# A change to a kernel

A Trainium2 kernel in raw Bass. Each change is traced through the code before it is run; then its result is given, and at the end why.

## The inputs

The reference program's inputs, by name, type and shape:

~~~text
x: float32 [8, 256, 128]
ctx_1024: float32 [8, 1601, 128]
mask_SxS2_fk0: float32 [256, 1601]
g_xattn: float32 [1]
g_ffn: float32 [1]
L0_xattn_Wq: float32 [128, 128]
L0_xattn_bq: float32 [128]
L0_xattn_Wk: float32 [128, 128]
L0_xattn_bk: float32 [128]
L0_xattn_Wv: float32 [128, 128]
L0_xattn_bv: float32 [128]
L0_xattn_Wo: float32 [128, 128]
L0_xattn_bo: float32 [128]
L0_ffn_W_fc: float32 [512, 128]
L0_ffn_b_fc: float32 [512]
L0_ffn_A_fc: float32 [16, 128]
L0_ffn_B_fc: float32 [512, 16]
L0_ffn_W_proj: float32 [128, 512]
L0_ffn_b_proj: float32 [128]
L0_ffn_A_proj: float32 [16, 512]
L0_ffn_B_proj: float32 [128, 16]
~~~

## The kernel

This version passes the check below. Parts that the changes do not touch are left out, as marked.

~~~python
import concourse.bass as bass
from concourse import mybir
from contextlib import ExitStack
def flamingo_block(nc, io):
    fp32, bf16, i32 = mybir.dt.float32, mybir.dt.bfloat16, mybir.dt.int32
    ALU = mybir.AluOpType
    ACT = mybir.ActivationFunctionType
    AX = mybir.AxisListType
    B, S, D = io["x"].shape
    KEYS = io["ctx_1024"].shape[1]
    F = io["L0_ffn_W_fc"].shape[0]
    RANK = io["L0_ffn_A_fc"].shape[0]
    P = 128
    NH, HD = 16, D // 16
    HG = 4
    G = NH // HG
    QT = S // P
    KT = -(-KEYS // P)
    TAIL = KEYS - (KT - 1) * P
    BANK = 512
    HALF = (KEYS + 1) // 2
# ... lines 22 to 27 stand in the diff
    KR = XR + TR
    FC = F // P
    TOK = B * S
    QSCALE = float(HD) ** -0.5
    BIG = 3.0e38
# ... lines 33 to 36 left out
    CHUNKS = 2 * QT * HG
# ... lines 38 to 42 left out
    def key_rows(t):
        return P if t < KT - 1 else TAIL
# ... lines 45 to 49 left out
    with ExitStack() as ctx:
        def sb(name, shape, dt):
            return ctx.enter_context(nc.sbuf_tensor(name, shape, dt))
        def sem(name):
            return ctx.enter_context(nc.semaphore(name))
        ps = ctx.enter_context(nc.psum_tensor("ps", [P, 8, BANK], fp32))
        def bank(n):
            return ps[:, n, :]
        k_op = sb("k_op", [P, G * HG * KEYS], bf16)
        q_ops = sb("q_ops", [P, 2, G * HG * S], bf16)
        q1_op = q_ops[:, 0, :].rearrange("p (g h s) -> p g h s", g=G, h=HG)
        q2_op = q_ops[:, 1, :].rearrange("p (g s) -> p g s", g=G)
        v_in = sb("v_in", [P, KT, D], fp32)
        v_op = sb("v_op", [P, G, KT, HG, 32], fp32)
        mask_q = sb("mask_q", [P, QT, KEYS], fp32)
        maskT = sb("maskT", [P, KT, PARTS, S], bf16)
        x_all = sb("x_all", [P, QT + B * QT, D], fp32)
        x_sb = x_all[:, QT:, :]
        work = sb("work", [P, B * G * S], fp32)
        pt = sb("pt", [P, 4, HG * S], fp32)
# ... lines 70 to 76 stand in the diff
        identb = sb("identb", [P, P], bf16)
        ones_m = sb("ones_m", [P, P], bf16)
        ones_f = sb("ones_f", [PARTS, P], fp32)
        gates = sb("gates", [P, 2], fp32)
        tgates = sb("tgates", [P, 2], fp32)
        stat = sb("stat", [P, 2], fp32)
        stat_m = sb("stat_m", [P, 1], fp32)
        flag_t = sb("flag_t", [1, 1], fp32)
        rng = sb("rng", [P, 4], fp32)
# ... lines 86 to 95 left out
        mx_part = sb("mx_part", [P, 2, HG * QT, 2], fp32)
        mx_neg = sb("mx_neg", [P, 2, HG * QT], fp32)
        mx_res = sb("mx_res", [P, 2, HG * QT], fp32)
        mx_bf = sb("mx_bf", [P, 2, HG * QT, PARTS], bf16)
# ... lines 100 to 107 left out
        kv_k = k_op[:, :].rearrange("p (g h k) -> p g h k", g=G, h=HG)
        off = 2 * HG * KEYS
        k_pool = k_op[:, off:off + 2 * PARTS * KEYS].rearrange("p (b a k) -> p b a k", b=2, a=PARTS)
        v_flat = v_op[:, :, :, :, :].rearrange("p g t h c -> p (g t h c)")
        v_out = v_flat[:, 0:2 * KT * D].rearrange("p (b t d) -> p b t d", b=2, t=KT)
        k_res = v_flat[:, 2 * KT * D:2 * KT * D + KEYS]
        ot_flat = work[:, :]
        ctx_in = ot_flat[:, 0:2 * KT * D].rearrange("p (b t d) -> p b t d", b=2, t=KT)
        ctxT = ot_flat[:, 2 * KT * D:2 * KT * D + 2 * KEYS].rearrange("p (b k) -> p b k", b=2)
        pt_flat = pt[:, :, :].rearrange("p n s -> p (n s)")
        k_full = pt_flat[:, 0:2 * KEYS].rearrange("p (b k) -> p b k", b=2)
# ... lines 119 to 121 left out
        q_bf = k_op[:, 0:PARTS * TOK].rearrange("p (a s) -> p a s", a=PARTS)
        q_full = k_op[:, PARTS * TOK:(PARTS + 2) * TOK].bitcast(fp32)
        mT_full = q_ops[:, :, :].rearrange("p a s -> p (a s)")[:, 0:2 * KT * S].bitcast(fp32)
        mask0 = v_in[:, :, :].rearrange("p t d -> p (t d)")[:, 0:KEYS]
# ... lines 126 to 132 stand in the diff
        x_nT = v_flat[:, 2 * QT * D:4 * QT * D].rearrange("p (b s) -> p b s", b=2)
        x_nS = v_flat[:, 4 * QT * D:6 * QT * D].rearrange("p (b t d) -> p b t d", b=2, t=QT)
        hT = pt_flat[:, 0:2 * FC * S].rearrange("p (b c s) -> p b c s", b=2, c=FC)
        o_raw = work[:, 0:2 * S].rearrange("p (b s) -> p b s", b=2)
        o_q = work[:, 2 * S:2 * S + QT * D].rearrange("p (t d) -> p t d", t=QT)
        w0 = 2 * S + QT * D
        oT = work[:, w0:w0 + S]
        w0 = w0 + S
# ... lines 141 to 148 left out
        blT_pj = sb("blT_pj", [RANK, D], fp32)
        o_inv = sb("o_inv", [P, QT, HG], fp32)
        inv_s = sb("inv_s", [P, 4], fp32)
        a_fc = sb("a_fc", [RANK, D], fp32)
# ... lines 153 to 159 stand in the diff
        proj_loaded = sem("proj_loaded")
        mask_loaded = sem("mask_loaded")
        ffn_loaded = sem("ffn_loaded")
        wo_loaded = sem("wo_loaded")
# ... lines 164 to 170 left out
        xn_ready = sem("xn_ready")
        xnT_ps = sem("xnT_ps")
        xnT_sb = sem("xnT_sb")
        q_ps = sem("q_ps")
# ... lines 175 to 180 stand in the diff
        differ_ready = sem("differ_ready")
        q_ops_set = sem("q_ops_set")
        slot_set = sem("slot_set")
        centred = sem("centred")
# ... lines 185 to 187 left out
        m0_split = sem("m0_split")
# ... lines 189 to 191 left out
        flag_part = sem("flag_part")
# ... lines 193 to 210 left out
        v_stored = [sem(f"v_stored{p}") for p in range(2)]
        ctxT_ps = sem("ctxT_ps")
        ctxT_sb = sem("ctxT_sb")
        k_ps = sem("k_ps")
        k_ev = sem("k_ev")
        v_ps = sem("v_ps")
        v_ev = sem("v_ev")
        k_split = sem("k_split")
        kq_loaded = [sem(f"kq_loaded{g}") for g in range(G)]
# ... lines 220 to 232 left out
        inv_ready = sem("inv_ready")
        o_norm = sem("o_norm")
        oT_ps = sem("oT_ps")
        oT_ready = sem("oT_ready")
# ... lines 237 to 242 stand in the diff
        xn2_ready = sem("xn2_ready")
        work_set = sem("work_set")
        stage_ready = sem("stage_ready")
        xT2_ps = sem("xT2_ps")
        xT2_sb = sem("xT2_sb")
        h_ps = sem("h_ps")
        h_sb = sem("h_sb")
        out_ps = sem("out_ps")
        out_ready = sem("out_ready")
# ... lines 252 to 258 stand in the diff
                return CHUNKS * (n + 2 * LEAD) // (2 * KT)
            return range(pos(half), pos(half + 1))
        def tiles(ap, n_):
            return ap[:, QT * n_:QT * (n_ + 1), :] if isinstance(n_, int) else ap[:, bass.ds(QT * n_, QT), :]
        FIRST = CHUNKS * 2 * LEAD // (2 * KT)
        @block.sync
        def _(sp):
            sp.dma_start(x_sb[:, :, :], io["x"].rearrange("b (t p) d -> p (b t) d", p=P)).then_inc(x_loaded, 16)
            for n, w in enumerate(("Wq", "Wk", "Wv")):
# ... lines 268 to 274 stand in the diff
                full = (KT - 1) * P
                sp.dma_start(ctx_in[:, p, 0:KT - 1, :],
                             io["ctx_1024"][b, 0:full, :].rearrange("(t p) d -> p t d", p=P)).then_inc(ctx_loaded[p], 16)
                sp.dma_start(ctx_in[0:TAIL, p, KT - 1, :], io["ctx_1024"][b, full:KEYS, :]).then_inc(ctx_loaded[p], 16)
            def leave(b, p):
                settled(sp, v_ev, TT * (b + 1) + 2)
                sp.dma_start(v_scr[b, 0:KT - 1, :, :].rearrange("t p d -> p t d"), v_out[:, p, 0:KT - 1, :]).then_inc(v_stored[p], 16)
                sp.dma_start(v_scr[b, KT - 1, 0:TAIL, :], v_out[0:TAIL, p, KT - 1, :]).then_inc(v_stored[p], 16)
                settled(sp, k_split, TT * (b + 1) + 8)
                for a in range(PARTS):
                    sp.dma_start(k_scr[b, :, a, :, :], k_pool[:, p, a, :]).then_inc(k_stored[p], 16)
            load_ctx(0, 0)
            sp.dma_start(w_o[:, :], io["L0_xattn_Wo"]).then_inc(wo_loaded, 16)
            sp.dma_start(bo_all[:, :], io["L0_xattn_bo"].rearrange("(a d) -> a d", a=1).to_broadcast([P, D])).then_inc(wo_loaded, 16)
            load_ctx(1, 1)
            sp.wait_ge(consts, 4)
            sp.wait_ge(m0_split, 1)
            for a in range(PARTS):
# ... lines 293 to 304 stand in the diff
                    settled(sp, ctxT_ps, TT * (2 * i + p + 1))
                    load_ctx(2 * i + p + 2, p)
# ... lines 307 to 323 stand in the diff
            sp.wait_ge(ext_flag, 1)
            sp.wait_ge(q_ops_set, 1)
            sp.wait_ge(slot_set, 1)
# ... lines 327 to 336 stand in the diff
                sp.wait_ge(k_stored[p], 48 * (B // 2 + 1))
                sp.wait_ge(v_stored[p], 32 * (B // 2 + 1))
# ... lines 339 to 345 stand in the diff
            with sp.Fori(1, B) as i:
                for g in range(G):
                    if g == 2:
# ... lines 349 to 351 left out
                    load_unit(i, g)
            def store_out(b, p):
                sp.dma_start(io["out"][b].rearrange("(t p) d -> p t d", p=P), out_sb[:, p, :, :]).then_inc(out_stored[p], 16)
            with sp.Fori(0, B // 2) as i:
# ... lines 356 to 361 left out
        def _(pool):
            n = [0]
            def link(ins):
                n[0] += 1
                ins.then_inc(pool_chain, 1)
                pool.wait_ge(pool_chain, n[0])
            nc.gpsimd.memset(half_neg[:, :], -0.5)
            link(nc.gpsimd.memset(ident[:, :], 0.0))
            link(nc.gpsimd.affine_select(out=ident[:, :], in_=ident[:, :], compare_op=ALU.not_equal, fill=1.0,
                                         base=0, pattern=[[-1, P]], channel_multiplier=1))
            nc.gpsimd.tensor_copy(identb[:, :], ident[:, :]).then_inc(consts, 1)
            link(nc.gpsimd.memset(ones_m[:, :], 0.0))
            nc.gpsimd.memset(ones_m[0:PARTS, :], 1.0).then_inc(consts, 1)
            nc.gpsimd.memset(ones_f[:, :], 1.0).then_inc(consts, 1)
            nc.gpsimd.memset(ext_sb[:, :], 1.0).then_inc(consts, 1)
            nc.gpsimd.memset(x_all[:, 0:QT, :], 0.0).then_inc(work_set, 1)
            pool.wait_ge(ln_ready, 1)
            link(nc.gpsimd.tensor_scalar(ln_var[:, :], ln_var[:, :], 1.0 / D, EPS, ALU.mult, ALU.add))
# ... lines 380 to 405 stand in the diff
            for t0, t1, rows in MT:
                nc.gpsimd.tensor_tensor(maskT[0:rows, t0:t1, 2, :], mT(t0, t1, rows), maskT[0:rows, t0:t1, 1, :], ALU.subtract).then_inc(mT_split, 1)
            pool.wait_ge(mT_split, 4)
            link(nc.gpsimd.memset(q_ops[:, :, :].bitcast(fp32), 0.0))
            nc.gpsimd.memset(q2_op[0:XR, :, :], 1.0).then_inc(q_ops_set, 1)
            for p in range(2):
                pool.wait_ge(v_stored[p], 32 * (B // 2 + 1))
            pool.wait_ge(k_split, TT * B + 8)
            link(nc.gpsimd.memset(v_op[:, :, :, :, :], 0.0))
            nc.gpsimd.memset(v_op[:, :, :, :, HD:HD + 1], 1.0).then_inc(v_op_set, 1)
            nc.gpsimd.memset(work[:, 0:2 * S + QT * D], 1.0).then_inc(work_set, 1)
# ... lines 417 to 421 left out
            def spread_v(b, g):
                src = v_in[:, :, HD * HG * g:HD * HG * (g + 1)].rearrange("p t (h d) -> p t h d", h=HG)
                nc.gpsimd.tensor_copy(v_op[:, g, 0:KT - 1, :, 0:HD], src[:, 0:KT - 1])
                nc.gpsimd.tensor_copy(v_op[0:TAIL, g, KT - 1, :, 0:HD], src[0:TAIL, KT - 1]).then_inc(v_op_ready, 1)
            def split_max(u, par):
# ... lines 427 to 429 left out
                nc.gpsimd.tensor_tensor(mx_res[:, par, :], mx_neg[:, par, :], mx_bf[:, par, :, 0], ALU.subtract).then_inc(mx_split, 1)
# ... lines 431 to 433 left out
                nc.gpsimd.tensor_tensor(mx_bf[:, par, :, 2], mx_res[:, par, :], mx_bf[:, par, :, 1], ALU.subtract).then_inc(mx_split, 1)
            def rstd(n_):
                settled(pool, var2, n_ + 1)
                nc.gpsimd.tensor_scalar(l_var[:, :], l_sum[:, :], 1.0 / D, EPS, ALU.mult, ALU.add).then_inc(rstd2, 1)
# ... lines 438 to 440 left out
                nc.gpsimd.tensor_tensor(xm, xm, b_pj[:, :].unsqueeze(1).to_broadcast([P, QT, D]), ALU.add).then_inc(x_out, 1)
# ... lines 442 to 456 left out
            with pool.Fori(0, B - 1) as i:
# ... lines 458 to 463 left out
        def _(act):
            act.dma_start(gates[:, 0:1], io["g_xattn"].rearrange("(a d) -> a d", a=1).to_broadcast([P, 1])).then_inc(ffn_loaded, 16)
            act.dma_start(gates[:, 1:2], io["g_ffn"].rearrange("(a d) -> a d", a=1).to_broadcast([P, 1])).then_inc(ffn_loaded, 16)
            act.dma_start(a_fc[:, :], io["L0_ffn_A_fc"]).then_inc(ffn_loaded, 16)
            act.dma_start(bl_fc[:, :, :], io["L0_ffn_B_fc"].rearrange("(c p) r -> p c r", p=P)).then_inc(ffn_loaded, 16)
            act.dma_start(bl_pj[:, :], io["L0_ffn_B_proj"]).then_inc(ffn_loaded, 16)
            act.dma_start(b_fc[:, :], io["L0_ffn_b_fc"].rearrange("(c p) -> p c", p=P),
                          allow_slow_non_contiguous=True).then_inc(ffn_loaded, 16)
            act.dma_start(b_pj[:, :], io["L0_ffn_b_proj"].rearrange("(a d) -> a d", a=1).to_broadcast([P, D])).then_inc(ffn_loaded, 16)
            act.wait_ge(ffn_loaded, 112)
            act.activation(tgates[:, :], gates[:, :], ACT.Tanh).then_inc(tanh_ready, 1)
            for t in range(KT):
                r = key_rows(t)
                act.wait_ge(mT_ps, t + 1)
                act.activation(mT_full[0:r, t * S:(t + 1) * S], bank(6 + t % 2)[0:r, 0:S], ACT.Copy).then_inc(mT_sb, 1)
            for c in range(4):
                act.wait_ge(xnT_ps, c + 1)
                act.activation(xnT[:, c * BANK:(c + 1) * BANK], bank(c), ACT.Copy).then_inc(xnT_sb, 1)
            act.wait_ge(proj_loaded, 96)
            nc.scalar.mul(b_qk[:, 2:3], b_qk[:, 0:1], QSCALE).then_inc(act_chain, 1)
            act.wait_ge(act_chain, 1)
            for c in range(4):
# ... lines 486 to 488 left out
                act.activation(q_bf[:, 0, cs], bank(4 + c), ACT.Identity, bias=b_qk[:, 2:3], scale=QSCALE).then_inc(q_ev, 1)
            act.wait_ge(ext_in, 48)
            act.wait_ge(xn_ready, 1)
            def pair(i):
                for p in range(2):
                    b = 2 * i + p
                    def take_ctx(c):
                        m = TT * b + c
                        lo, hi = CH[c]
                        act.wait_ge(v_ps, m + 1)
                        act.wait_ge(ctxT_ps, m + 1)
                        act.activation(ctxT[:, p, lo:hi], bank(c % 2)[:, 0:hi - lo], ACT.Copy).then_inc(ctxT_sb, 1)
                    def take_k(c):
                        m = TT * b + c
                        lo, hi = CH[c]
                        act.wait_ge(k_split, m + 1)
# ... lines 505 to 517 stand in the diff
            for t0, t1, rows in ((0, KT - 1, P), (KT - 1, KT, TAIL)):
                act.activation(maskT[0:rows, t0:t1, 1, :], mT_full[0:rows, t0 * S:t1 * S].rearrange("p (t s) -> p t s", s=S),
                               ACT.Copy).then_inc(mT_mid, 1)
            with act.Fori(B // 4, B // 2) as i:
                pair(i)
            def take_max(u, g):
                act.wait_ge(mxT_ps, u + 1)
                act.activation(q2_op[0:PARTS, g, :], bank(6 + g % 2)[:, :].bitcast(bf16)[0:PARTS, :], ACT.Copy).then_inc(mxT_sb, 1)
            def unit(i, g, last):
                for t in range(KT):
                    step = KT * (G * i + g) + t
                    r = key_rows(t)
                    slot = (KT * g + t) % 4
                    for h in range(2):
# ... lines 532 to 534 left out
                        act.activation(pt[0:r, slot, h * BANK:(h + 1) * BANK], bank(4 + h)[0:r, :], ACT.Exp).then_inc(exp_done, 1)
# ... lines 536 to 538 left out
            with act.Fori(0, B - 1) as i:
# ... lines 540 to 544 left out
            with act.Fori(0, B // 2) as i:
                for p in range(2):
                    for c in range(FC):
                        if c % 2 == 0:
                            act.wait_ge(h_ps, FC // 2 * (2 * i + p) + c // 2 + 1)
                        act.activation(hT[:, p, c, :], bank(2 * p + c // 2)[:, (c % 2) * S:(c % 2 + 1) * S], ACT.Gelu,
                                       bias=b_fc[:, c:c + 1]).then_inc(h_sb, 1)
        @block.vector
        def _(dve):
            n = [0]
            def link(ins):
                n[0] += 1
                ins.then_inc(dve_chain, 1)
                dve.wait_ge(dve_chain, n[0])
            for s_, d_ in ((ctxT_sb, 2), (k_ev, 2), (v_ps, 8), (v_ev, 2), (k_split, 8), (pv_done, 4), (o_done, 4),
                           (k_stored[0], 48), (k_stored[1], 48), (v_stored[0], 32), (v_stored[1], 32), (out_stored[0], 16), (out_stored[1], 16),
                           (o_norm, 1), (out_ready, 1)):
                dve.sem_inc(s_, d_)
            def bc(ap):
                return ap.unsqueeze(2).to_broadcast([P, B * QT, D])
            dve.wait_ge(x_loaded, 16)
            link(nc.vector.reduce_sum(ln_sum[:, :], x_sb[:, :, :], AX.X))
            link(nc.vector.tensor_scalar(ln_mean[:, :], ln_sum[:, :], 1.0 / D, None, ALU.mult))
            link(nc.vector.tensor_tensor(qn[:, :, :], x_sb[:, :, :], bc(ln_mean[:, :]), ALU.subtract))
            link(nc.vector.tensor_tensor(qsq[:, :, :], qn[:, :, :], qn[:, :, :], ALU.mult))
            nc.vector.reduce_sum(ln_var[:, :], qsq[:, :, :], AX.X).then_inc(ln_ready, 1)
            dve.wait_ge(mask_loaded, 32)
# ... lines 572 to 578 stand in the diff
            nc.vector.tensor_tensor(m0_parts[0:1, 2 * KEYS:3 * KEYS], m0_res[0:1, :], m0_parts[0:1, KEYS:2 * KEYS], ALU.subtract).then_inc(m0_split, 1)
            link(nc.vector.reduce_max(rng[:, 2:3], mask0[:, :], AX.X))
            link(nc.vector.tensor_scalar(rng[:, 3:4], rng[:, 2:3], PLAIN_TOP, None, ALU.is_gt))
            link(nc.vector.tensor_scalar(rng[:, 2:3], rng[:, 2:3], -PLAIN_TOP, None, ALU.is_lt))
            dve.wait_ge(mT_sb, KT)
# ... lines 584 to 604 stand in the diff
                        dve.wait_ge(k_ev, m + 1 + 2)
                        nc.vector.tensor_tensor(k_res[:, lo:hi], k_full[:, p, lo:hi], k_pool[:, p, 0, lo:hi], ALU.subtract).then_inc(ksub, 1)
                        dve.wait_ge(ksub, 2 * m + 1)
# ... lines 608 to 629 stand in the diff
                lo = half * HALF
                width = min(HALF, KEYS - lo)
                pos = CHUNKS * u + c
                two = ps[:, 2 * half:2 * half + 2, :].rearrange("p a n -> p (a n)")
                settled(dve, s1_ready, pos + 1)
                nc.vector.tensor_tensor_reduce(out=two[:, 0:width], in0=two[:, 0:width],
                                               in1=mask_q[:, qh % QT, lo:lo + width], scale=1.0, scalar=-3.4e38,
                                               op0=ALU.add, op1=ALU.max,
                                               accum_out=mx_part[:, g % 2, qh, half:half + 1]).then_inc(s1_done, 1)
                if c == CHUNKS - 1:
                    dve.wait_ge(s1_done, pos + 1)
                    nc.vector.tensor_reduce(mx_neg[:, g % 2, :], mx_part[:, g % 2, :, :], AX.X, ALU.max,
                                            negate=True).then_inc(mx_ready, 1)
            def normalise(u, slot):
                turned = bank(6 + slot % 2)[:, S:2 * S].rearrange("p (t j r) -> p t j r", t=QT, j=HG)
                dve.wait_ge(o_norm, u + 1)
                settled(dve, o_turned, u + 1)
                nc.vector.reciprocal(o_inv[:, :, :], turned[:, :, :, HD]).then_inc(inv_ready, 1)
                dve.wait_ge(inv_ready, u + 1)
                nc.vector.tensor_tensor(o_q[:, :, HG * HD * slot:HG * HD * (slot + 1)].rearrange("p t (j d) -> p t j d", j=HG),
                                        turned[:, :, :, 0:HD], o_inv[:, :, :].unsqueeze(3).to_broadcast([P, QT, HG, HD]),
                                        ALU.mult).then_inc(o_norm, 1)
            def take_oT(n_):
                dve.wait_ge(oT_ps, n_ + 1)
                nc.vector.tensor_copy(oT, bank(7)[:, 0:S]).then_inc(oT_ready, 1)
            def take_y(n_):
                dve.wait_ge(y_ps, n_ + 1)
                nc.vector.scalar_tensor_tensor(out=tiles(x_all, n_), in0=bank(7)[:, S:S + QT * D].rearrange("p (t d) -> p t d", t=QT),
                                               scalar=tgates[:, 0:1], in1=tiles(x_all, n_),
                                               op0=ALU.mult, op1=ALU.add).then_inc(mid_ready, 1)
            def norm_step(n_, k):
                xm = tiles(x_all, n_)
                if k == 0:
                    settled(dve, mid_ready, n_ + 1)
                    nc.vector.reduce_sum(l_mean[:, :], xm, AX.X).then_inc(ln2, 1)
                elif k == 1:
                    dve.wait_ge(ln2, 4 * n_ + 1)
                    nc.vector.tensor_scalar(l_mean[:, :], l_mean[:, :], 1.0 / D, None, ALU.mult).then_inc(ln2, 1)
                elif k == 2:
                    dve.wait_ge(ln2, 4 * n_ + 2)
                    nc.vector.tensor_tensor(x_c, xm, l_mean[:, :].unsqueeze(2).to_broadcast([P, QT, D]), ALU.subtract).then_inc(ln2, 1)
                elif k == 3:
                    dve.wait_ge(ln2, 4 * n_ + 3)
                    nc.vector.tensor_tensor(x_q, x_c, x_c, ALU.mult).then_inc(ln2, 1)
                elif k == 4:
                    dve.wait_ge(ln2, 4 * n_ + 4)
                    nc.vector.reduce_sum(l_sum[:, :], x_q, AX.X).then_inc(var2, 1)
                else:
                    dve.wait_ge(rstd2, 2 * n_ + 2)
                    nc.vector.tensor_tensor(tiles(x_n, n_), x_c, l_rstd[:, :].unsqueeze(2).to_broadcast([P, QT, D]),
                                            ALU.mult).then_inc(xn2_ready, 1)
# ... lines 681 to 684 left out
            def take_x(b, p=None):
                p = b % 2 if p is None else p
                dve.wait_ge(xT2_ps, b + 1)
                nc.vector.tensor_copy(x_nT[:, p, :], bank(6)[:, 0:S]).then_inc(xT2_sb, 1)
            def finish(b, p=None, i=0):
# ... lines 690 to 694 left out
                nc.vector.scalar_tensor_tensor(out=out_sb[:, p, :, :], in0=bank(4 + p)[:, 0:QT * D].rearrange("p (t d) -> p t d", t=QT),
                                               scalar=tgates[:, 1:2], in1=tiles(x_all, b + 1),
                                               op0=ALU.mult, op1=ALU.add).then_inc(out_ready, 1)
            def quantise(k, w, r_):
                link(nc.vector.tensor_scalar(wf_a, w, inv_s[:, 2 + k:3 + k], MAGIC, ALU.mult, ALU.add))
                link(nc.vector.tensor_scalar(wf_b, wf_a, -MAGIC, -QMAX - 1.0, ALU.add, ALU.max))
                link(nc.vector.tensor_scalar(wf_a, wf_b, QMAX, inv_s[:, k:k + 1], ALU.min, ALU.mult))
                link(nc.vector.tensor_tensor(wf_b, wf_a, w, ALU.subtract))
                nc.vector.tensor_tensor(r_, wf_b, w, ALU.add).then_inc(wq_ready, 1)
                dve.wait_ge(wq_ready, 1 + k)
            def prepare(t):
                if t == PREPARE:
                    dve.wait_ge(weights_loaded, 48)
                    link(nc.vector.tensor_reduce(stat[:, 0:1], wf_in, AX.X, ALU.max, apply_absolute_value=True))
                    nc.vector.tensor_reduce(stat[:, 1:2], wp_in, AX.X, ALU.max, apply_absolute_value=True).then_inc(stat_ready, 1)
                if t == PREPARE + 1:
                    dve.wait_ge(lora_ps, 1)
                    nc.vector.tensor_scalar(blT_fc, bank(0)[0:RANK, :], 2.0, None, ALU.mult).then_inc(lora_sb, 1)
                    dve.wait_ge(lora_ps, 2)
                    nc.vector.tensor_scalar(blT_pj[:, :], bank(1)[0:RANK, 0:D], 2.0, None, ALU.mult).then_inc(lora_sb, 1)
                    dve.wait_ge(stat_ps, 1)
                    link(nc.vector.reduce_max(stat_t[:, :], bank(2)[0:2, 0:P], AX.X))
                    nc.vector.tensor_scalar(stat_d[:, :], ident[0:2, 0:2], stat_t[:, 0:1], None, ALU.mult).then_inc(stat_diag, 1)
                if t == PREPARE + 2:
                    dve.wait_ge(stat_ps, 2)
                    link(nc.vector.tensor_copy(allstat[:, :], bank(2)[:, 0:2]))
                    link(nc.vector.tensor_scalar(inv_s[:, 0:2], allstat[:, :], 1.0 / QMAX, None, ALU.mult))
                    link(nc.vector.reciprocal(inv_s[:, 2:4], inv_s[:, 0:2]))
# ... lines 723 to 735 left out
            def unit(i, g, last):
# ... lines 737 to 753 left out
                nc.vector.tensor_copy(o_raw[:, g % 2, :], bank(6 + g % 2)[:, 0:S]).then_inc(o_done, 1)
# ... lines 755 to 758 left out
            with dve.Fori(0, B - 1) as i:
# ... lines 760 to 772 left out
            with dve.Fori(0, B // 2 - 2) as i:
# ... lines 774 to 782 left out
        def _(pe):
            pe.wait_ge(consts, 4)
            pe.wait_ge(clamp, 1)
            for t in range(KT):
# ... lines 787 to 789 left out
                for k in range(QT):
                    m = nc.tensor.transpose(bank(6 + t % 2)[0:r, k * P:(k + 1) * P], mask_q[:, k, t * P:t * P + r], ident[:, :])
                m.then_inc(mT_ps, 1)
            pe.wait_ge(xn_ready, 1)
            for c in range(4):
                for k in range(4):
                    m = nc.tensor.transpose(bank(c)[:, k * P:(k + 1) * P], qn[:, 4 * c + k, :], ident[:, :])
                m.then_inc(xnT_ps, 1)
            pe.wait_ge(proj_loaded, 96)
            pe.wait_ge(mT_sb, KT)
# ... lines 800 to 805 stand in the diff
                    def turn(c):
                        pe.wait_ge(ctxT_sb, TT * b + c + 1)
                        for t in range(4 * c, min(4 * c + 4, KT)):
                            r = key_rows(t)
                            m = nc.tensor.transpose(bank(c % 2)[:, (t % 4) * P:(t % 4) * P + r], ctx_in[0:r, p, t, :], ident[0:r, 0:r])
                        m.then_inc(ctxT_ps, 1)
                    def project(c):
                        n_ = TT * b + c
                        lo, hi = CH[c]
                        pe.wait_ge(ctxT_sb, n_ + 1 + 2)
                        pe.wait_ge(k_ev, n_ + 1)
                        nc.tensor.matmul(bank(2 + c % 2)[:, 0:hi - lo], w_qkv[:, 1, :], ctxT[:, p, lo:hi],
                                         start=True, stop=True).then_inc(k_ps, 1)
                        pe.wait_ge(v_ev, n_ + 1)
                        for t in range(4 * c, min(4 * c + 4, KT)):
                            r = key_rows(t)
                            m = nc.tensor.matmul(bank(4 + c % 2)[0:r, (t % 4) * D:(t % 4 + 1) * D],
                                                 ctxT[:, p, t * P:t * P + r], w_qkv[:, 2, :], start=True, stop=True)
                        m.then_inc(v_ps, 1)
                    pe.wait_ge(ctx_loaded[p], 32 * (i + 1))
                    turn(0)
                    for c in range(TT):
                        if c + 1 < TT:
                            turn(c + 1)
                        if isinstance(i, int) and i == 0 and p == 0 and c == 0:
# ... lines 831 to 844 stand in the diff
            def chunk(i, g, c):
                u = G * i + g
                slot = g % G
                qh, half = c // 2, c % 2
                h, qt = qh // QT, qh % QT
                lo = half * HALF
# ... lines 851 to 857 stand in the diff
                for k, (a, z) in enumerate(cuts(width)):
                    m = nc.tensor.matmul(ps[:, 2 * half + k, 0:z - a], q1_op[:, slot, h, qt * P:(qt + 1) * P],
                                         kv_k[:, slot, h, lo + a:lo + z], start=True, stop=True)
                m.then_inc(s1_ready, 1)
            def turn_max(u, slot, batch):
                pe.wait_ge(mx_split, 4 * (u + 1))
                pe.wait_ge(o_norm, u + 1)
                if slot == 1:
                    pe.wait_ge(mid_ready, batch + 1)
                rows = bank(6 + slot % 2)[:, :].bitcast(bf16)
                for j in range(HG * QT):
                    m = nc.tensor.transpose(rows[0:PARTS, j * P:(j + 1) * P], mx_bf[:, slot % 2, j, :], identb[:, :])
                m.then_inc(mxT_ps, 1)
            def sweep2(i, g, t, arm):
                slot = g % G
# ... lines 873 to 876 left out
                for k in range(2):
# ... lines 878 to 880 left out
                    if arm == "general":
                        for a in range(PARTS):
                            nc.tensor.matmul(out.rearrange("p (h s) -> p h s", h=2), identb[0:r, 0:r],
                                             maskT[0:r, t, a, :].unsqueeze(1).to_broadcast([r, 2, S]),
                                             start=(a == 0), stop=False)
                    for h in range(2 * k, 2 * k + 2):
                        m = nc.tensor.matmul(out[:, (h % 2) * S:(h % 2 + 1) * S], kv_k[:, slot, h, t * P:t * P + r],
                                             q2_op[:, slot, h * S:(h + 1) * S],
                                             start=(arm != "general"), stop=(arm != "general"))
                    if arm == "general":
                        m = nc.tensor.matmul(out, ones_m[:, 0:r], q2_op[:, slot, 2 * k * S:(2 * k + 2) * S],
                                             start=False, stop=True)
                    m.then_inc(s2_ready, 1)
            def multiply_v(i, g, t):
# ... lines 895 to 899 left out
                for h in range(HG):
                    m = nc.tensor.matmul(bank(6 + g % 2)[32 * h:32 * h + 32, 0:S], v_op[0:r, g, t, h, :],
                                         pt[0:r, (KT * g + t) % 4, h * S:(h + 1) * S],
                                         start=(t == 0), stop=(t == KT - 1))
                m.then_inc(pv_done, 1)
            def turn_o(u, par):
                pe.wait_ge(o_done, u + 4)
                for t in range(QT):
                    m = nc.tensor.transpose(bank(6 + par)[:, S + t * P:S + (t + 1) * P], o_raw[:, par, t * P:(t + 1) * P], ident[:, :])
# ... lines 909 to 914 left out
            def project_o(n_):
                pe.wait_ge(oT_ready, n_ + 1)
                for t in range(QT):
                    m = nc.tensor.matmul(bank(7)[:, S + t * D:S + (t + 1) * D], oT[:, t * P:(t + 1) * P], w_o[:, :],
# ... lines 919 to 928 left out
            def widen(b, p=None):
                p = b % 2 if p is None else p
                pe.wait_ge(xT2_sb, b + 1)
                for c in range(FC):
                    m = nc.tensor.matmul(bank(2 * p + c // 2)[:, (c % 2) * S:(c % 2 + 1) * S], w_fcT[:, c * P:(c + 1) * P],
# ... lines 934 to 983 left out
            def unit(i, g, last, arm):
# ... lines 985 to 990 left out
                for t in range(KT):
# ... lines 992 to 1002 left out
                    if t == MX_STEP and not final:
                        turn_max(G * i + g + 1, (g + 1) % G, i)
# ... lines 1005 to 1008 left out
            def either(body):
                with pe.If(general != 0):
                    body("general")
# ... lines 1012 to 1024 stand in the diff
            either(lambda arm: [unit(B - 1, g, True, arm) for g in range(G)])
            turn_o(B * G, 1)
            widen(1)
            turn_back(B)
# ... lines 1029 to 1032 left out
            with pe.Fori(0, B // 2 - 2) as i:
# ... lines 1034 to 1043 left out
_INS = ['x', 'ctx_1024', 'mask_SxS2_fk0', 'g_xattn', 'g_ffn', 'L0_xattn_Wq', 'L0_xattn_bq', 'L0_xattn_Wk', 'L0_xattn_bk',
        'L0_xattn_Wv', 'L0_xattn_bv', 'L0_xattn_Wo', 'L0_xattn_bo', 'L0_ffn_W_fc', 'L0_ffn_b_fc', 'L0_ffn_A_fc',
        'L0_ffn_B_fc', 'L0_ffn_W_proj', 'L0_ffn_b_proj', 'L0_ffn_A_proj', 'L0_ffn_B_proj']
def kernel(**inputs):
# ... lines 1048 to 1052 left out
    arrays, io = {}, {}
    for name in _INS:
        a = _np.ascontiguousarray(inputs[name])
        arrays[f"in_{name}"] = a
        io[name] = nc.dram_tensor(f"in_{name}", a.shape, _mybir.dt.from_np(a.dtype), kind="ExternalInput").ap()
    shape = arrays["in_x"].shape
    io["out"] = nc.dram_tensor("out_0", shape, _mybir.dt.float32, kind="ExternalOutput").ap()
    flamingo_block(nc, io)
    r = _run(nc, [arrays], core_ids=[0])
    return r.results[0]["out_0"]
~~~

## The check

Each version is built for the chip and then run in the instruction-level simulator with its race detector on. The run must end, and the outputs must be finite and agree with the reference within bounds. A version can fail by a data race, a semaphore race, a deadlock, NaN or inf, wrong values, a read of memory that it has not written, or a refusal by the build. The simulator fills memory that was never written with NaN and refuses most reads of bytes that still belong to an earlier tile.

## Change 1, to the kernel above

~~~diff
--- before.py
+++ after.py
@@ -22,6 +22,7 @@
     PARTS = 3
     K_PART = [0, 1, 2, 0, 1, 0]
     Q_PART = [0, 0, 0, 1, 1, 2]
+    FIRST_TERM = [0, 3, 5]
     TERMS = len(K_PART)
     TR = TERMS * HD
     XR = 2 * PARTS
@@ -70,7 +71,7 @@
         ext_sb = sb("ext_sb", [XR, KEYS], bf16)
         w_qkv = sb("w_qkv", [P, 3, D], fp32)
         b_qk = sb("b_qk", [P, 3], fp32)
-        bv_all = sb("bv_all", [P, D], fp32)
+        bv_col = sb("bv_col", [P, 1], fp32)
         w_o = sb("w_o", [P, D], fp32)
         bo_all = sb("bo_all", [P, D], fp32)
         ident = sb("ident", [P, P], fp32)
@@ -126,7 +127,7 @@
         m0_off = off + PARTS * KEYS
         m0_parts = k_op[:, m0_off:m0_off + PARTS * KEYS]
         differ1 = ot_flat[:, 2 * KT * D + 2 * KEYS:2 * KT * D + 3 * KEYS]
-        m0_res = differ1
+        m0_res = k_op[:, off:off + 2 * KEYS].bitcast(fp32)
         differ0 = v_flat[:, 2 * KT * D + KEYS:2 * KT * D + 2 * KEYS]
         slots = k_op[:, :].bitcast(fp32).rearrange("p (g k) -> p g k", g=G)
         out_sb = v_flat[:, 0:2 * QT * D].rearrange("p (b t d) -> p b t d", b=2, t=QT)
@@ -153,7 +154,7 @@
         bl_fc = sb("bl_fc", [P, FC, RANK], fp32)
         bl_pj = sb("bl_pj", [P, RANK], fp32)
         k_scr = nc.dram_tensor("k_scr", [B, NH, PARTS, HD, KEYS], bf16, kind="Internal").ap()
-        q_scr = nc.dram_tensor("q_scr", [NH, PARTS, HD, B * S], bf16, kind="Internal").ap()
+        q_scr = nc.dram_tensor("q_scr", [NH, TERMS, HD, B * S], bf16, kind="Internal").ap()
         v_scr = nc.dram_tensor("v_scr", [B, KT, P, D], fp32, kind="Internal").ap()
         passed = sem("passed")
         x_loaded = sem("x_loaded")
@@ -175,6 +176,7 @@
         q_ev = sem("q_ev")
         q_split = sem("q_split")
         q_stored = sem("q_stored")
+        q_repeated = sem("q_repeated")
         clamp = sem("clamp")
         mT_hi = sem("mT_hi")
         mT_mid = sem("mT_mid")
@@ -237,6 +239,8 @@
         y_ps = sem("y_ps")
         mid_ready = sem("mid_ready")
         bo_ready = sem("bo_ready")
+        bvo_ps = sem("bvo_ps")
+        bvo_ready = sem("bvo_ready")
         ln2 = sem("ln2")
         var2 = sem("var2")
         rstd2 = sem("rstd2")
@@ -252,7 +256,8 @@
         out_stored = [sem(f"out_stored{p}") for p in range(2)]
         block = ctx.enter_context(nc.Block())
         TT = (KT + 3) // 4
-        UNIT_LOADS = 16 * (PARTS + 2 * TERMS)
+        FIRST_LOADS = 16 * (PARTS + 2 * TERMS)
+        UNIT_LOADS = 16 * (PARTS + 2)
         CH = cuts(KEYS)
         def chunks_ahead(half):
             def pos(n):
@@ -268,7 +273,7 @@
                 sp.dma_start(w_qkv[:, n, :], io["L0_xattn_" + w]).then_inc(proj_loaded, 16)
             sp.dma_start(b_qk[:, 0:1], io["L0_xattn_bq"].rearrange("(d a) -> d a", a=1)).then_inc(proj_loaded, 16)
             sp.dma_start(b_qk[:, 1:2], io["L0_xattn_bk"].rearrange("(d a) -> d a", a=1)).then_inc(proj_loaded, 16)
-            sp.dma_start(bv_all[:, :], io["L0_xattn_bv"].rearrange("(a d) -> a d", a=1).to_broadcast([P, D])).then_inc(proj_loaded, 16)
+            sp.dma_start(bv_col[:, :], io["L0_xattn_bv"].rearrange("(d a) -> d a", a=1)).then_inc(proj_loaded, 16)
             sp.dma_start(mask_q[:, :, :], io["mask_SxS2_fk0"].rearrange("(t p) k -> p t k", p=P)).then_inc(mask_loaded, 16)
             sp.dma_start(mask0[:, :], io["mask_SxS2_fk0"][0:1, :].to_broadcast([P, KEYS])).then_inc(mask_loaded, 16)
             def load_ctx(b, p):
@@ -293,12 +298,12 @@
                 sp.dma_start(ext_sb[PARTS + a:PARTS + a + 1, :], m0_parts[0:1, a * KEYS:(a + 1) * KEYS]).then_inc(ext_in, 16)
             sp.wait_ge(ctxT_ps, TT)
             load_ctx(2, 0)
-            sp.wait_ge(q_split, 3)
-            for a in range(PARTS):
-                sp.dma_start(q_scr[:, a, :, :], q_bf[:, a, :]).then_inc(q_stored, 16)
             leave(0, 0)
             sp.wait_ge(ctxT_ps, 2 * TT)
             load_ctx(3, 1)
+            sp.wait_ge(q_split, 3)
+            for a in range(PARTS):
+                sp.dma_start(q_scr[:, FIRST_TERM[a], :, :], q_bf[:, a, :]).then_inc(q_stored, 16)
             leave(1, 1)
             with sp.Fori(1, B // 2 - 1) as i:
                 for p in range(2):
@@ -307,17 +312,21 @@
                     leave(2 * i + p, p)
             def first_rows(g):
                 sp.dma_start(kv_k[0:XR, g, :, :], ext_sb[:, :].unsqueeze(1).to_broadcast([XR, HG, KEYS])).then_inc(ext_out[g], 16)
-            def load_unit(b, g):
+            def load_unit(b, g, first=False):
                 h0 = HG * g
                 for r0, np_ in ((0, 3), (3, 2), (5, 1)):
                     sp.dma_start(kv_k[XR + HD * r0:XR + HD * (r0 + np_), g, :, :],
                                  k_scr[b, h0:h0 + HG, 0:np_, :, :].rearrange("h a d k -> (a d) h k")).then_inc(kq_loaded[g], 16)
-                for a, r0, reps in ((0, 0, 3), (1, 3, 2), (2, 5, 1)):
-                    for n in range(r0, r0 + reps):
-                        src = q_scr[h0:h0 + HG, a, :, bass.ds(b * S, S)].rearrange("h d s -> d h s")
+                if first:
+                    for n in range(TERMS):
+                        src = q_scr[h0:h0 + HG, FIRST_TERM[Q_PART[n]], :, 0:S].rearrange("h d s -> d h s")
                         rows = slice(XR + HD * n, XR + HD * (n + 1))
                         sp.dma_start(q1_op[rows, g, :, :], src).then_inc(kq_loaded[g], 16)
                         sp.dma_start(q2_op[rows, g, :].rearrange("r (h s) -> r h s", h=HG), src).then_inc(kq_loaded[g], 16)
+                    return
+                src = q_scr[h0:h0 + HG, :, :, bass.ds(b * S, S)].rearrange("h t d s -> (t d) h s")
+                sp.dma_start(q1_op[XR:KR, g, :, :], src).then_inc(kq_loaded[g], 16)
+                sp.dma_start(q2_op[XR:KR, g, :].rearrange("r (h s) -> r h s", h=HG), src).then_inc(kq_loaded[g], 16)
             def load_v(b):
                 sp.dma_start(v_in[:, 0:KT - 1, :], v_scr[b, 0:KT - 1, :, :].rearrange("t p d -> p t d")).then_inc(v_loaded, 16)
                 sp.dma_start(v_in[0:TAIL, KT - 1, :], v_scr[b, KT - 1, 0:TAIL, :]).then_inc(v_loaded, 16)
@@ -327,10 +336,10 @@
             sp.wait_ge(q_stored, 16 * PARTS)
             sp.wait_ge(k_stored[0], 48 * 2)
             first_rows(0)
-            load_unit(0, 0)
+            load_unit(0, 0, True)
             leave(B - 2, 0)
             first_rows(1)
-            load_unit(0, 1)
+            load_unit(0, 1, True)
             leave(B - 1, 1)
             load_v(0)
             for p in range(2):
@@ -339,7 +348,11 @@
             for g in range(2, G):
                 sp.wait_ge(slot_set, g)
                 first_rows(g)
-                load_unit(0, g)
+                load_unit(0, g, True)
+            for n in range(TERMS):
+                if n != FIRST_TERM[Q_PART[n]]:
+                    sp.dma_start(q_scr[:, n, :, :], q_scr[:, FIRST_TERM[Q_PART[n]], :, :]).then_inc(q_repeated, 16)
+            sp.wait_ge(q_repeated, 16 * (TERMS - PARTS))
             sp.dma_start(wf_in.rearrange("p (c d) -> p c d", c=FC), io["L0_ffn_W_fc"].rearrange("(c p) d -> p c d", p=P)).then_inc(weights_loaded, 16)
             sp.dma_start(wp_in, io["L0_ffn_W_proj"]).then_inc(weights_loaded, 16)
             sp.dma_start(a_pj, io["L0_ffn_A_proj"]).then_inc(weights_loaded, 16)
@@ -380,26 +393,25 @@
             nc.gpsimd.tensor_tensor(ln_rstd[:, :], ln_var[:, :], half_neg[:, :], ALU.pow).then_inc(rstd_ready, 1)
             pool.wait_ge(tanh_ready, 1)
             link(nc.gpsimd.tensor_scalar(b_pj[:, :], b_pj[:, :], tgates[:, 1:2], None, ALU.mult))
-            pool.wait_ge(wo_loaded, 32)
-            link(nc.gpsimd.tensor_scalar(bo_all[:, :], bo_all[:, :], tgates[:, 0:1], None, ALU.mult))
-            pool.wait_ge(xn_ready, 1)
-            nc.gpsimd.tensor_tensor(x_sb[:, :, :], x_sb[:, :, :], bo_all[:, :].unsqueeze(1).to_broadcast([P, B * QT, D]),
-                                    ALU.add).then_inc(bo_ready, 1)
+            pool.wait_ge(clamp, 2)
+            nc.gpsimd.tensor_tensor(differ0, mask_q[:, 0, :], mask0[:, :], ALU.subtract).then_inc(differ_ready, 1)
+            nc.gpsimd.tensor_tensor(differ1, mask_q[:, 1, :], mask0[:, :], ALU.subtract).then_inc(differ_ready, 1)
             pool.wait_ge(q_ev, 4)
             nc.gpsimd.tensor_tensor(q_full[:, :], q_full[:, :], q_bf[:, 0, :], ALU.subtract).then_inc(q_split, 1)
             pool.wait_ge(q_split, 1)
             nc.gpsimd.tensor_copy(q_bf[:, 1, :], q_full[:, :]).then_inc(q_split, 1)
             pool.wait_ge(q_split, 2)
             nc.gpsimd.tensor_tensor(q_bf[:, 2, :], q_full[:, :], q_bf[:, 1, :], ALU.subtract).then_inc(q_split, 1)
-            pool.wait_ge(m0_split, 1)
-            nc.gpsimd.tensor_tensor(differ0, mask_q[:, 0, :], mask0[:, :], ALU.subtract).then_inc(differ_ready, 1)
-            nc.gpsimd.tensor_tensor(differ1, mask_q[:, 1, :], mask0[:, :], ALU.subtract).then_inc(differ_ready, 1)
             MT = ((0, KT - 1, P), (KT - 1, KT, TAIL))
             def mT(t0, t1, rows):
                 return mT_full[0:rows, t0 * S:t1 * S].rearrange("p (t s) -> p t s", s=S)
             pool.wait_ge(mT_hi, 2)
             for t0, t1, rows in MT:
                 nc.gpsimd.tensor_tensor(mT(t0, t1, rows), mT(t0, t1, rows), maskT[0:rows, t0:t1, 0, :], ALU.subtract).then_inc(mT_split, 1)
+            pool.wait_ge(bvo_ready, 1)
+            link(nc.gpsimd.tensor_scalar(bo_all[:, :], bo_all[:, :], tgates[:, 0:1], None, ALU.mult))
+            nc.gpsimd.tensor_tensor(x_sb[:, :, :], x_sb[:, :, :], bo_all[:, :].unsqueeze(1).to_broadcast([P, B * QT, D]),
+                                    ALU.add).then_inc(bo_ready, 1)
             pool.wait_ge(q_stored, 16 * PARTS)
             nc.gpsimd.memset(slots[:, 0:2, :], 0.0).then_inc(slot_set, 1)
             pool.wait_ge(mT_mid, 2)
@@ -505,13 +517,22 @@
                         act.wait_ge(k_ps, m + 1)
                         act.activation(k_full[:, p, lo:hi], bank(2 + c % 2)[:, 0:hi - lo], ACT.Identity, bias=b_qk[:, 1:2])
                         act.activation(k_pool[:, p, 0, lo:hi], bank(2 + c % 2)[:, 0:hi - lo], ACT.Identity, bias=b_qk[:, 1:2]).then_inc(k_ev, 1)
+                    def take_v(c):
+                        m = TT * b + c
+                        nt = min(4, KT - 4 * c)
+                        rows = P if nt == 4 else TAIL
+                        act.wait_ge(v_ps, m + 1 + 8)
+                        act.activation(v_out[0:rows, p, 4 * c:4 * c + nt, :],
+                                       bank(4 + c % 2)[0:rows, 0:nt * D].rearrange("p (t d) -> p t d", d=D), ACT.Copy).then_inc(v_ev, 1)
                     take_ctx(0)
                     for c in range(TT):
                         if c + 1 < TT:
                             take_ctx(c + 1)
                         if c == 0:
                             act.wait_ge(k_stored[p], 48 * (i + 1))
+                            act.wait_ge(v_stored[p], 32 * (i + 1))
                         take_k(c)
+                        take_v(c)
             with act.Fori(0, B // 4) as i:
                 pair(i)
             act.wait_ge(mT_split, 2)
@@ -572,7 +593,8 @@
             nc.vector.tensor_scalar(mask_q[:, :, :], mask_q[:, :, :], -BIG, BIG, ALU.max, ALU.min).then_inc(clamp, 1)
             dve.wait_ge(rstd_ready, 1)
             nc.vector.tensor_tensor(qn[:, :, :], qn[:, :, :], bc(ln_rstd[:, :]), ALU.mult).then_inc(xn_ready, 1)
-            link(nc.vector.tensor_scalar(mask0[:, :], mask0[:, :], -BIG, BIG, ALU.max, ALU.min))
+            nc.vector.tensor_scalar(mask0[:, :], mask0[:, :], -BIG, BIG, ALU.max, ALU.min).then_inc(clamp, 1)
+            dve.wait_ge(clamp, 2)
             link(nc.vector.tensor_copy(m0_parts[0:1, 0:KEYS], mask0[0:1, :]))
             link(nc.vector.tensor_tensor(m0_res[0:1, :], mask0[0:1, :], m0_parts[0:1, 0:KEYS], ALU.subtract))
             link(nc.vector.tensor_copy(m0_parts[0:1, KEYS:2 * KEYS], m0_res[0:1, :]))
@@ -584,21 +606,20 @@
             for t0, t1, rows in ((0, KT - 1, P), (KT - 1, KT, TAIL)):
                 nc.vector.tensor_copy(maskT[0:rows, t0:t1, 0, :],
                                       mT_full[0:rows, t0 * S:t1 * S].rearrange("p (t s) -> p t s", s=S)).then_inc(mT_hi, 1)
+            dve.wait_ge(differ_ready, 2)
+            nc.vector.tensor_reduce(rng[:, 0:1], differ0, AX.X, ALU.max, apply_absolute_value=True)
+            link(nc.vector.tensor_reduce(rng[:, 1:2], differ1, AX.X, ALU.max, apply_absolute_value=True))
+            link(nc.vector.tensor_scalar(rng[:, 0:2], rng[:, 0:2], 0.0, None, ALU.is_gt))
+            nc.vector.tensor_reduce(stat_m[:, :], rng[:, :], AX.X, ALU.max).then_inc(flag_part, 1)
+            dve.wait_ge(bvo_ps, 1)
+            nc.vector.tensor_tensor(bo_all[:, :], bank(6)[:, 0:D], bo_all[:, :], ALU.add).then_inc(bvo_ready, 1)
             ksub = sem("ksub")
             dve.wait_ge(ext_in, 48)
             def pair(i):
                 for p in range(2):
                     b = 2 * i + p
-                    dve.wait_ge(v_stored[p], 32 * (i + 1))
                     for c in range(TT):
                         m = TT * b + c
-                        dve.wait_ge(v_ps, m + 1 + 8)
-                        nt = min(4, KT - 4 * c)
-                        rows = P if nt == 4 else TAIL
-                        nc.vector.tensor_tensor(v_out[0:rows, p, 4 * c:4 * c + nt, :],
-                                                bank(4 + c % 2)[0:rows, 0:nt * D].rearrange("p (t d) -> p t d", d=D),
-                                                bv_all[0:rows, :].unsqueeze(1).to_broadcast([rows, nt, D]),
-                                                ALU.add).then_inc(v_ev, 1)
                         lo, hi = CH[c]
                         if c == 0:
                             dve.wait_ge(k_stored[p], 48 * (i + 1))
@@ -608,22 +629,17 @@
                         nc.vector.tensor_copy(k_pool[:, p, 1, lo:hi], k_res[:, lo:hi]).then_inc(ksub, 1)
                         dve.wait_ge(ksub, 2 * m + 2)
                         nc.vector.tensor_tensor(k_pool[:, p, 2, lo:hi], k_res[:, lo:hi], k_pool[:, p, 1, lo:hi], ALU.subtract).then_inc(k_split, 1)
-            with dve.Fori(0, B // 4) as i:
-                pair(i)
-            dve.wait_ge(differ_ready, 2)
-            nc.vector.tensor_reduce(rng[:, 0:1], differ0, AX.X, ALU.max, apply_absolute_value=True)
-            link(nc.vector.tensor_reduce(rng[:, 1:2], differ1, AX.X, ALU.max, apply_absolute_value=True))
-            link(nc.vector.tensor_scalar(rng[:, 0:2], rng[:, 0:2], 0.0, None, ALU.is_gt))
-            nc.vector.tensor_reduce(stat_m[:, :], rng[:, :], AX.X, ALU.max).then_inc(flag_part, 1)
-            pair(B // 4)
+            pair(0)
             dve.wait_ge(flag_ps, 1)
             nc.vector.reduce_max(flag_t[:, :], bank(6)[0:1, 0:P], AX.X).then_inc(flag_row, 1)
             dve.wait_ge(flag_row, 1)
             nc.vector.tensor_copy(general_i[:, :], flag_t[:, :]).then_inc(flag_ready, 1)
+            pair(1)
             dve.wait_ge(flag_ps, 2)
             link(nc.vector.tensor_scalar(plain[:, :], bank(6)[:, 0:1], -1.0, 1.0, ALU.mult, ALU.add))
             nc.vector.tensor_scalar(ext_sb[:, :], ext_sb[:, :], plain[0:XR, 0:1], None, ALU.mult).then_inc(ext_flag, 1)
-            pair(B // 2 - 1)
+            with dve.Fori(2, B // 2) as i:
+                pair(i)
             def chunk(i, g, c):
                 u = G * i + g
                 qh, half = c // 2, c % 2
@@ -800,6 +816,9 @@
             for c in range(4):
                 pe.wait_ge(xnT_sb, c + 1)
                 nc.tensor.matmul(bank(4 + c), w_qkv[:, 0, :], xnT[:, c * BANK:(c + 1) * BANK], start=True, stop=True).then_inc(q_ps, 1)
+            pe.wait_ge(q_ev, 3)
+            pe.wait_ge(wo_loaded, 32)
+            nc.tensor.matmul(bank(6)[:, 0:D], bv_col[:, 0:1].to_broadcast([P, P]), w_o[:, :], start=True, stop=True).then_inc(bvo_ps, 1)
             def pair(i):
                 for p in range(2):
                     b = 2 * i + p
@@ -831,14 +850,14 @@
                             pe.wait_ge(q_ev, 4)
                         project(c)
             pair(0)
-            with pe.Fori(1, B // 4) as i:
-                pair(i)
             pe.wait_ge(flag_part, 1)
+            pe.wait_ge(bvo_ready, 1)
             nc.tensor.transpose(bank(6)[0:1, 0:P], stat_m[:, :], ident[:, :]).then_inc(flag_ps, 1)
-            pair(B // 4)
+            pair(1)
             pe.wait_ge(flag_row, 1)
             nc.tensor.matmul(bank(6)[:, 0:1], ones_f[0:1, :], flag_t[:, :], start=True, stop=True).then_inc(flag_ps, 1)
-            pair(B // 2 - 1)
+            with pe.Fori(2, B // 2) as i:
+                pair(i)
             pe.wait_ge(flag_ready, 1)
             pe.wait_ge(ext_flag, 1)
             general = pe.value_load(general_i[0:1, 0:1], min_val=0, max_val=1)
@@ -851,7 +870,7 @@
                 width = min(HALF, KEYS - lo)
                 pos = CHUNKS * u + c
                 if c == 0:
-                    pe.wait_ge(kq_loaded[slot], UNIT_LOADS * (i + g // G + 1))
+                    pe.wait_ge(kq_loaded[slot], FIRST_LOADS + UNIT_LOADS * (i + g // G))
                     pe.wait_ge(ext_out[slot], 16)
                 if not (isinstance(i, int) and pos < 2):
                     pe.wait_ge(s1_done, pos - 1)
@@ -1012,13 +1031,16 @@
                 with pe.Else():
                     body("plain")
             pe.wait_ge(wo_loaded, 32)
-            pe.wait_ge(work_set, 2)
             pe.wait_ge(mT_split, 4)
+            for left in (ctxT_sb, k_ev, v_ev):
+                pe.wait_ge(left, TT * B + 2)
             for c in range(CHUNKS):
                 chunk(0, 0, c)
             for c in range(FIRST):
                 chunk(0, 1, c)
-            turn_max(0, 0, 0)
+                if c == 2:
+                    turn_max(0, 0, 0)
+            pe.wait_ge(work_set, 2)
             either(lambda arm: sweep2(0, 0, 0, arm))
             with pe.Fori(0, B - 1) as i:
                 either(lambda arm: [unit(i, g, False, arm) for g in range(G)])
~~~

### Trace

1. Hunks in order, no judgement.
 - `FIRST_TERM = [0, 3, 5]` is added.
 - `bv_all` [P, D] becomes `bv_col` [P, 1].
 - `m0_res` moves from `differ1` to `k_op[:, off:off + 2*KEYS]`, read as fp32.
 - `q_scr` gets TERMS rows.
 - Semaphores `q_repeated`, `bvo_ps` and `bvo_ready` are added; `FIRST_LOADS` is added and `UNIT_LOADS` changed.
 - SP: the q stores move after `load_ctx(3, 1)`; `load_unit` gets a `first` form; DRAM copies fill the repeated rows.
 - Pool: the differ ops move forward; the `bo_all`/`x_sb` ops move back.
 - ACT: `take_v` is added.
 - DVE: the v eviction is dropped, `clamp` gets a second increment, the flag reductions and the bias add come before the pairs, and the loops are re-cut.
 - PE: a `bv_col` matmul into bank 6, flag work one pair earlier, a new count in the `kq_loaded` wait of `chunk`, `turn_max` at `c == 2`, a later `work_set`, and three new waits before the chunks.

2. Sizes. Four 512-column chunks give TOK = 2048. Two heads' S per bank gives S = 256, so QT = 2, B = 8, HD = 8, XR = 6, KR = 54. `k_split` starts at 8, two batches of TT, which fits TT = 4. `nt == 4 else TAIL` then gives KT = 13 and KEYS between 1537 and 1664.

3. `m0_res`. Does it hit `q_full`? `q_full` is `k_op` elements 6144 to 10240. `off` is 8*KEYS, at least 12296, so they are disjoint. The byte offset 16*KEYS is a multiple of 4. It covers `k_pool[:, 0, 0:2]`, while `m0_parts` starts at `off + 3*KEYS`. ACT writes `k_pool` only after `act.wait_ge(ext_in, 48)`; those DMAs follow `sp.wait_ge(m0_split, 1)`, the last use of `m0_res`. Closed.

4. Early differ ops. Pool waits `clamp` at 2. The DVE mask_q clamp gives 1 and the mask0 clamp gives 2, on one in-order engine, so both inputs are complete. `differ1` no longer holds `m0_res`. `differ0` is `v_flat` from 2*KT*D + KEYS, beyond `k_res`. Could it meet `qn`, `qsq` or `xnT`, now that `q_ev` 4 and `xn_ready` no longer come first? Their definitions are left out, so nothing printed shows an overlap. This stays a residual risk.

5. Bias fold. `bv_col` is read after `proj_loaded` 96 (six DMAs of 16) and `w_o` after `wo_loaded` 32. The stationary operand is one column with step 0, and the fp32 result takes 128 columns of bank 6. It computes the sum over k of bv[k]*Wo[k, n] in every row. Attention weights sum to one after `o_inv`, so adding bv before or after averaging is equal. Values agree.

6. Is bank 6 free? q chunk c = 2 used `bank(4 + c)` = 6, and PE waits `q_ev` 3, its ACT eviction. The mask transposes were evicted by `mT_sb` KT. DVE reads bank 6 after `bvo_ps`; the flag transpose waits `bvo_ready`; the flag matmul waits `flag_row`. No two engines meet there.

7. `bo_all` and `x_sb`. The DVE add reads DMA data already covered through PE's `wo_loaded` wait. Pool scales after `bvo_ready`, and `link` orders scale before use. Pool lost `xn_ready`: can its write to `x_sb` hit DVE's mean subtraction? `bvo_ready` comes from a later DVE instruction and that subtraction was linked, so no.

8. `take_v` on ACT. Each batch waits `v_stored[p]` 32*(i+1), met at i = 0 by the initial 32. For m = 0 it waits `v_ps` 9, the initial 8 plus one. PE's project n_ waits `v_ev` n_+1: 1 and 2 pass on the initial 2, and n_ = 2 needs 3, ACT's eviction 0, the last user of bank 4. A middle n_ = 17 needs 18, sixteen evictions. At the last, n_ = 31, it needs 32, thirty evictions, covering eviction 29 of bank 5. ACT's sequence ctx(c+1), k(c), v(c) matches PE's turn(c+1), k matmul, v matmul, so no cycle. The tail chunk writes TAIL rows at t = 12, as before.

9. Can DVE's initial `sem_inc` on `v_ev` race with ACT's increments? ACT first waits `ext_in` 48, which depends on `m0_split`, later on DVE than all the initial increments. Ordered.

10. DVE pairs without the v add. Each chunk's subtraction writes its own columns `k_res[:, lo:hi]`, so the same columns are rewritten only in the next batch. The removed add lay between the chunks but gave no wait on the reader. The Trainium skill, in the VectorE text, warns about same-engine read-after-write; here each dependent read keeps its `ksub` wait, and the `ksub` waits of the chunks in between cover the last read before its columns are rewritten. Does not fail.

11. Startup deadlock. SP's `leave(0, 0)` needs DVE pair(0), which needs `ext_in`, `differ_ready` and `bvo_ps`. Those come from earlier SP DMAs, from Pool after `clamp`, and from PE after q chunk 2. `q_split` 3 needs `q_ev` and the waits ahead of it on Pool, `clamp` 2 among them. DVE's `flag_ps` 1 follows PE pair(0), and `flag_ps` 2 follows PE pair(1), which DVE has also finished by then. Pool waits `q_stored` after `bvo_ready`, and SP reaches the stores after `ctxT_ps` 8. No cycle.

12. Repeated q rows. Stores fill rows 0, 3, 5. First units read `FIRST_TERM[Q_PART[n]]`: 0,0,0,3,3,5, all stored. Copies fill 1, 2 and 4 from 0, 0 and 3: three DMAs, 48, equal to `16 * (TERMS - PARTS)`. The wait precedes `Fori(1, B)`. `(t d)` has uniform step TOK and 48 rows, matching `XR:KR`. The skill's DMA page says same-queue DMAs are unordered; `q_stored` and `q_repeated` waits supply the order.

13. Load counts. First: 3 + 12 = 15 DMAs, 240. Later: 3 + 2 = 5, 80. The wait is 240 for batch 0, 320 for batch 1 and 240 + 7*80 = 800 for batch 7. These match.

14. PE start of attention. Before banks 0 to 3 are reused, `ctxT_sb`, `k_ev` and `v_ev` must reach 34, exactly 2 + 32. These replace what `work_set` 2 implied about evictions. Slots 0 and 1 stay below `off`, so `k_pool` is untouched. `turn_max` writes bank 6 after `ext_flag`, whose producer follows DVE's last read of it; `o_norm` 1 is initial. Pool reaches `split_max` after its work memset anyway.

15. Is `turn_max` always issued? It needs FIRST above 2, so 32*LEAD//26 of at least 3, LEAD at least 3. LEAD's line is left out, so this cannot be shown either way.

16. No certain fault appears. The riskiest new access is ACT's `take_v` with its shared banks 4 and 5, closed by `pe.wait_ge(v_ev, n_ + 1)`. The hidden aliases of step 4 and LEAD remain. The forecast is a pass.

Verdict before the run: it passes the check (chance of passing: 77 in 100).

### Result

The version passed the check.

## Why change 1 passed

A near version failed with a data race:

~~~text
PsumBankConflict: PSUM bank conflict (core 0): PE WRITE(ps) and the earlier Activation READ(ps) both use PSUM bank 2, partitions 0-31, and nothing orders them: the earlier instruction is Activation instruction #160 and engine PE is only synchronized with Activation instructions through #158.
Prior Instruction I-996 : ACT Activation out=[dt.bfloat16@k_op_set+18635:[[25616, 128], [1, 512]]] in=[dt.float32@ps_set+1024:[[4096, 128], [1, 512]], dt.float32@b_qk_set+1:[[3, 128], [1, 1]], 1, 0] func=ActivationFunctionType.Identity  update:S[k_ev]++1
[cut]
~~~

From that version to this one:

~~~diff
--- before.py
+++ after.py
@@ -1033,4 +1033,6 @@
             pe.wait_ge(wo_loaded, 32)
             pe.wait_ge(mT_split, 4)
+            for left in (ctxT_sb, k_ev, v_ev):
+                pe.wait_ge(left, TT * B + 2)
             for c in range(CHUNKS):
                 chunk(0, 0, c)
~~~

The weak place is the handover from projection to attention. Before the change, `pe.wait_ge(work_set, 2)` stood in front of the chunks. Pool's `work` memset follows `k_split` at `TT * B + 8`, so that wait implied every key eviction was over. Change 1 moves it behind the chunks.

PE's own wait on key evictions inside `project` is `pe.wait_ge(k_ev, n_ + 1)`, which is 32 at n_ = 31. With the initial 2 it covers 30 evictions and leaves m = 30 (bank 2) and m = 31 (bank 3) open. `chunk` with half = 1 writes banks 2 and 3. The loop over `left` requires 34 = 2 + 32, which closes both.

The near version lacks only that loop. Its message names ACT's bank 2 read that updates `k_ev`. Row length 25616 gives KEYS = 1601, and offset 18635 = 8*1601 + 3*1601 + 1024, which is p = 1, c = 2, likely of the last batch. Being synchronised through #158 fits `ctxT_sb`, since `project` already waits 34 there; so of the loop's three waits `ctxT_sb` adds nothing here, and `k_ev` is the first that covers the read. Banks 4 and 5 are first rewritten in `sweep2`, behind `work_set`.

The rule is in the message and in the Trainium skill's PSUM page: two engines on one bank and quadrant must be ordered.

On a chip. No chip run of this version is shown, and a pass in the simulator leaves that open.

The trace in hindsight. The forecast was right. Step 14 decided it: it names the three waits, the count 34, and that they replace what `work_set` 2 implied. It does not count the two key evictions that `project` leaves open, and step 16 ranks `take_v` as the riskier access, though the near run failed on `k_ev`. 

Steps 4 and 15 rested on left-out lines. The simulator pass settles for the checker that the earlier differ ops hit nothing live. It also makes FIRST of at least 3 likely, since without `turn_max(0, 0, 0)` the first unit's maxima would not be turned. The near message confirms KT = 13, with KEYS = 1601 inside step 2's range.

To carry over. When a wait is moved later past PSUM writes, list every eviction it implied and count what the writer's remaining waits cover; a ring of two banks leaves the last two evictions unobserved unless the final count, or something that implies it as `work_set` 2 did, is awaited.
